# A change to a kernel

A Trainium2 kernel in raw Bass for eight cores. Each change is traced through the code before it is run; then its result is given, and at the end why.

## The inputs

From the reference program:

~~~python
kernel_name = 'mk_prb_d1_jaxref_2048_f175f1'
def setup_inputs(seed: int = 0):
    np.random.seed(seed)
    _w = jnp.asarray
    def _L0_attn_setup():
        import jax, jax.numpy as jnp
        import numpy as np
        D_MODEL = 2048
        D_INNER = 4096
        LN_EPS = 1e-05
        key = jax.random.key(seed)
        k1, k2, k3, k4 = jax.random.split(key, 4)
        B, S = (2, 4096)
        x = jax.random.normal(k1, (B, S, D_MODEL), dtype=jnp.float32)
        gamma = jnp.ones((D_MODEL,), dtype=jnp.float32)
        beta = jnp.zeros((D_MODEL,), dtype=jnp.float32)
        W_in = jax.random.normal(k2, (2 * D_INNER, D_MODEL), dtype=jnp.float32) * 0.02
        W_out = jax.random.normal(k3, (D_MODEL, D_INNER), dtype=jnp.float32) * 0.02
        dt_min, dt_max = (0.001, 0.1)
        dt = jax.random.uniform(k4, (D_INNER,), dtype=jnp.float32) * (dt_max - dt_min) + dt_min
        return {'x': x, 'gamma': gamma, 'beta': beta, 'W_in': W_in, 'W_out': W_out, 'dt': dt}
    _L0_attn_in = _L0_attn_setup()
    def _L0_ffn_setup():
        import jax, jax.numpy as jnp
        import numpy as np
        ZERO_POINT = 128.0
        def _dequant(wq, scale):
            return (wq.astype(jnp.float32) - ZERO_POINT) * scale[:, None]
        key = jax.random.key(seed)
        ks = jax.random.split(key, 7)
        H, I = (2048, 8192)
        B, S = (2, 2048)
        hidden_state = jax.random.normal(ks[0], (B, S, H), dtype=jnp.float32)
        gate_w = jax.random.randint(ks[1], (I, H), 0, 256, dtype=jnp.int32)
        up_w = jax.random.randint(ks[2], (I, H), 0, 256, dtype=jnp.int32)
        down_w = jax.random.randint(ks[3], (H, I), 0, 256, dtype=jnp.int32)
        gate_scale = jax.random.uniform(ks[4], (I,), dtype=jnp.float32) * 0.02
        up_scale = jax.random.uniform(ks[5], (I,), dtype=jnp.float32) * 0.02
        down_scale = jax.random.uniform(ks[6], (H,), dtype=jnp.float32) * 0.02
        return {'hidden_state': hidden_state, 'gate_w': gate_w, 'gate_scale': gate_scale, 'up_w': up_w, 'up_scale': up_scale, 'down_w': down_w, 'down_scale': down_scale}
    _L0_ffn_in = _L0_ffn_setup()
    _d = {
        "L0_attn_x": _L0_attn_in["x"],
        "L0_attn_gamma": _L0_attn_in["gamma"],
        "L0_attn_beta": _L0_attn_in["beta"],
        "L0_attn_W_in": _L0_attn_in["W_in"],
        "L0_attn_W_out": _L0_attn_in["W_out"],
        "L0_attn_dt": _L0_attn_in["dt"],
        "L0_ffn_gate_w": _L0_ffn_in["gate_w"],
        "L0_ffn_gate_scale": _L0_ffn_in["gate_scale"],
        "L0_ffn_up_w": _L0_ffn_in["up_w"],
        "L0_ffn_up_scale": _L0_ffn_in["up_scale"],
        "L0_ffn_down_w": _L0_ffn_in["down_w"],
        "L0_ffn_down_scale": _L0_ffn_in["down_scale"],
    }
    _x0 = _d["L0_attn_x"]
    _d["L0_attn_x"] = jax.random.normal(jax.random.fold_in(jax.random.key(seed), 1), (16, 2048, 2048), dtype=_x0.dtype)
    del _x0
    return _d
~~~

## The kernel

This version passes the check below. Parts that the changes do not touch are left out, as marked.

~~~python
import numpy as np
from contextlib import ExitStack
import concourse.bass as bass
import concourse.mybir as mybir
import concourse.bass_utils as _bu
from concourse.bass_utils import run_bass_kernel_spmd
_orig_run_command = _bu.run_command
def _run_command_ldwopt(argv, **kwargs):
    argv = [a.replace("--enable-ldw-opt=false", "--enable-ldw-opt=true")
            if isinstance(a, str) else a for a in argv]
    return _orig_run_command(argv, **kwargs)
if _bu.run_command is not _run_command_ldwopt:
    _bu.run_command = _run_command_ldwopt
F32 = mybir.dt.float32
BF16 = mybir.dt.bfloat16
I32 = mybir.dt.int32
AF = mybir.ActivationFunctionType
ALU = mybir.AluOpType
AX = mybir.AxisListType
D = 2048
DI = 4096
II = 8192
TPC = 4096
TILE = 1024
NT = TPC // TILE
EPS = 1e-5
H = 512
BANK = {5: 0, 3: 0, 6: 0, 2: 1, 4: 1, 7: 1, 1: 2}
FIRST = (2, 5, 1)
ORDER = (2, 5, 1, 4, 3, 7, 6)
R_W = 7
R_RAW = 3
SEQ = []
# ... lines 34 to 45 left out
NG = len(SEQ)
GI = {g: i for i, g in enumerate(SEQ)}
PROD = []
# ... lines 49 to 59 left out
NM = len(PROD)
STEPS = []
# ... lines 62 to 69 left out
IDX = {pm: i + 1 for i, pm in enumerate(PROD)}
UNITS = [g for g in SEQ if g[0] in "zgpu" or g[2] % 2 == 0]
NU = len(UNITS)
ND = sum(g[0] == "d" for g in UNITS)
D_OF = {u: sum(g[0] == "d" for g in UNITS[:u]) for u in range(NU)}
def loaded(t, u):
    kind, _, hc = UNITS[u]
    return kind == "d" and (t > 1 or (t == 1 and hc < 4))
def stored(t, u):
    kind, _, hc = UNITS[u]
    return kind == "d" and ((t == 0 and hc < 4) or (t == 1 and hc >= 4))
def both_groups(u):
    gi = GI[UNITS[u]]
    return sorted([(gi, m) for m in ORDER] + [(gi + 1, m) for m in ORDER], key=IDX.get)
def slots_of(t):
    out = []
    for u, (kind, n, hc) in enumerate(UNITS):
        gi = GI[(kind, n, hc)]
        for j, m in enumerate(ORDER):
            if loaded(t, u):
                out.append((u, both_groups(u)[2 * j:2 * j + 2], j))
            elif kind in "bd":
                out.append((u, [(gi, m), (gi + 1, m)], j))
            else:
                out.append((u, [(gi, m)], j))
    return sorted(out, key=lambda x: IDX[x[1][0]])
SLOTS = [s + (t,) for t in range(NT) for s in slots_of(t)]
NSLOT = len(SLOTS) // NT
SLOT_OF = {(t,) + pm: (place, h) for _, pms, place, t in SLOTS for h, pm in enumerate(pms)}
FREE, S_BEFORE, V_UPTO, A_UPTO, S_UPTO = [], [], [], [], []
PIECE = {}
# ... lines 101 to 109 left out
    elif _pms[0][1] in (3, 4):
# ... lines 111 to 121 left out
FORMED = [(t, u) for t in range(NT) for u in range(NU) if not loaded(t, u)]
F_OF = {tu: f for f, tu in enumerate(FORMED)}
U_SLOTS = {}
for _n, _s in enumerate(SLOTS):
    U_SLOTS.setdefault((_s[3], _s[0]), []).append(_n)
U_FIRST = {tu: min(ns) for tu, ns in U_SLOTS.items()}
U_LAST = {tu: max(ns) for tu, ns in U_SLOTS.items()}
INT_UPTO = []
# ... lines 130 to 133 left out
def counts(kinds):
    out, n = [], 0
    for g in SEQ:
        n += g[0] in kinds
        out.append(n)
    return out
N_AC = counts("zgpu")
N_L = counts("bd")
N_D = counts("d")
N_ZP = counts("zp")
N_O = counts("gubd")
N_GU = counts("gu")
N_G = counts("g")
FIRST_LOAD = {}
for _n, _s in enumerate(SLOTS):
    if loaded(_s[3], _s[0]):
        FIRST_LOAD.setdefault(_s[3], _n)
def upto(table, G):
    t, gi = divmod(G, NG)
    return table[-1] * t + table[gi]
def kind_of(G):
    return SEQ[G % NG][0]
def mdone(G, m):
    t, gi = divmod(G, NG)
    return t * NM + IDX[(gi, m)]
def build():
    nc = bass.Bass("TRN2", target_bir_lowering=False)
    x_td = nc.dram_tensor("x_td", [TPC, D], F32, kind="ExternalInput")
    x_dt = nc.dram_tensor("x_dt", [D, TILE], F32, kind="ExternalInput")
    x_ln = nc.dram_tensor("x_ln", [NT - 1, 32, 128, 512], F32, kind="ExternalInput")
    w_a = nc.dram_tensor("w_a", [32, 128, 4096], F32, kind="ExternalInput")
    w_b = nc.dram_tensor("w_b", [16, 128, 4096], F32, kind="ExternalInput")
    w_c = nc.dram_tensor("w_c", [64, 128, 4096], I32, kind="ExternalInput")
    w_d = nc.dram_tensor("w_d", [32, 128, 4096], I32, kind="ExternalInput")
    gamma_pm = nc.dram_tensor("gamma_pm", [128, 16], F32, kind="ExternalInput")
    beta_pm = nc.dram_tensor("beta_pm", [128, 16], F32, kind="ExternalInput")
    sg_pm = nc.dram_tensor("sg_pm", [128, 64], F32, kind="ExternalInput")
    su_pm = nc.dram_tensor("su_pm", [128, 64], F32, kind="ExternalInput")
    sd_pm = nc.dram_tensor("sd_pm", [128, 16], F32, kind="ExternalInput")
    dt_pm = nc.dram_tensor("dt_pm", [128, 32], F32, kind="ExternalInput")
    out_dt = nc.dram_tensor("out_dt", [D, TPC], F32, kind="ExternalOutput")
    w_scr = nc.dram_tensor("w_scr", [ND, 128, 14, H], BF16)
    x_scr = nc.dram_tensor("x_scr", [NT, 2, 4, 128, 4096], BF16)
    base_scr = nc.dram_tensor("base_scr", [NT, 16, 128, TILE], F32)
    rows_scr = nc.dram_tensor("rows_scr", [NT, 4, 3, 2, 128], F32)
    st = ExitStack()
    with st:
        def sem(name):
            return st.enter_context(nc.semaphore(name))
        def sems(name, n):
            return [sem(f"{name}{j}") for j in range(n)]
        def sb(name, shape, dt_):
            return st.enter_context(nc.sbuf_tensor(name, shape, dt_))
# ... lines 187 to 198 left out
        a_rows = sem("a_rows")
        a_rs = sem("a_rs")
        v_mu = sem("v_mu")
        p_mu = sem("p_mu")
# ... lines 203 to 205 left out
        a_aff = sem("a_aff")
        g_stg = sem("g_stg")
        g_base = sem("g_base")
        s_st = sem("s_st")
        v_bst = sem("v_bst")
# ... lines 211 to 234 left out
        g_u = sem("g_u")
        v_v = sem("v_v")
        a_v = sem("a_v")
        a_y2 = sem("a_y2")
        a_x2 = sem("a_x2")
        v_y2 = sem("v_y2")
        v_x2 = sem("v_x2")
        v_y3 = sem("v_y3")
        v_x3 = sem("v_x3")
        g_a = sem("g_a")
        a_sg = sem("a_sg")
        v_clip = sem("v_clip")
# ... lines 247 to 255 left out
        X = sb("X", [128, 7 * 4096], BF16)
        acc = sb("acc", [128, 16 * TILE], F32)
        hop = sb("hop", [128, 4 * 7 * H], BF16)
        W = sb("W", [128, R_W * 1024], BF16)
        raw = sb("raw", [128, R_RAW * 4096], BF16)
        T = sb("T", [128, 4 * H], F32)
        sgb = sb("sgb", [128, 4 * H], BF16)
        LN = sb("LN", [128, 2304], F32)
        psx = st.enter_context(nc.psum_tensor("psx", [128, H], F32))
        ps = [st.enter_context(nc.psum_tensor(f"ps{s}", [128, 3 * H], F32)) for s in range(2)]
        ln_row = LN[:, 0:768]
        ln_x = LN[:, 768:1280]
        ln_n = LN[:, 1280:1792]
        ln_o = [LN[:, 1792:2048].bitcast(BF16), LN[:, 2048:2304].bitcast(BF16)]
        st_buf = LN[:, 768:1792]
        bst = LN[:, 1792:1984]
        mv = LN[:, 1984:2000]
        st3 = LN[:, 2000:2024]
        ve = LN[:, 2024:2032]
        nt_ = LN[:, 2032:2040]
        def xt_chunk(c):
            src = X[:, c * 4096:(c + 1) * 4096] if c < 7 else hop[:, 0:4096]
            return src.bitcast(F32)
        x2t = [hop[:, 0:4096].bitcast(F32), hop[:, 4096:8192].bitcast(F32)]
        rs_row = hop[:, 10240:14336].bitcast(F32)
        stage = [LN[:, 512:768].bitcast(BF16), LN[:, 2048:2304].bitcast(BF16)]
        mup = LN[0:96, 0:512].bitcast(BF16)
        mu96 = sgb[:, 1024:1792]
        frac = LN[:, 2040:2041].bitcast(BF16)[:, 0:1]
        ident = sgb[:, 512:640]
        ones = sgb[:, 640:768]
        sp3 = [sgb[:, 768 + 32 * i:768 + 32 * i + 24] for i in range(3)]
        rem = sgb[:, 864:912].bitcast(F32)
        dsp = [sgb[:, 912 + 2 * i:914 + 2 * i] for i in range(3)]
        row_t = LN[0:24, 2048:2176]
        ident_n = LN[:, 0:64].bitcast(BF16)
        ones_n = LN[:, 64:128].bitcast(BF16)
        sp3_n = [LN[:, 128 + 16 * i:144 + 16 * i].bitcast(BF16)[:, 0:24] for i in range(3)]
        rem_n = LN[:, 176:200]
        def srow(r, h):
            j = 2 * r + h
            return ps[j // 3][:, (j % 3) * H:(j % 3 + 1) * H]
        def half(buf, h):
            return buf.rearrange("p (k n) -> p k n", k=2)[:, :, h * H:(h + 1) * H]
        def piece0(i):
            return i // 4, i // 2 % 2, i % 2
        def both(row):
            return row.unsqueeze(1).broadcast_to([128, 2, H])
        XB = (2, 6, 7, 5)
        def xsum(m, c):
            return 4 * (1, 4, 3, 7, 6).index(m) + c + 1
        def xop(m, kt, n=1):
            return X[:, (m - 1) * 4096 + kt * H:(m - 1) * 4096 + (kt + n) * H]
        def hopm(q, m):
            o = (q * 7 + m - 1) * H
            return hop[:, o:o + H]
        def bank(G, m):
            b = BANK[m]
            return ps[G % 2][:, b * H:(b + 1) * H]
        def tmp(G, j):
            o = ((G % 2) * 2 + j) * H
            return T[:, o:o + H]
        def accq(hc, r, c):
            o = (hc + 8 * r) * TILE + c * H
            return acc[:, o:o + H]
        def blk4(j):
            return sgb[:, j * H:(j + 1) * H]
        def wslot(N):
            place = SLOTS[N][2]
            return W[:, place * 1024:(place + 1) * 1024]
        def rawb(f, b):
            o = (f % R_RAW) * 4096 + b * 1024
            return raw[:, o:o + 1024]
        def pair_of(G):
            return upto(N_GU, G) - (kind_of(G) in "gu")
        def pe(e):
            e.wait_ge(g_id, 2)
# ... lines 333 to 339 left out
            for r in range(3):
                for c in range(8):
                    for i in range(3):
                        mm = e.matmul(srow(r, c // 4)[:, (c % 4) * 128:(c % 4 + 1) * 128],
                                      sp3[i][:, r * 8 + c:r * 8 + c + 1].broadcast_to([128, 128]), ident,
                                      start=(i == 0), stop=(i == 2), skip_group_check=True)
# ... lines 346 to 355 left out
            def turn_rows(t):
                e.wait_ge(g_id, 2 * t + 4)
                e.wait_ge(v_sp, t + 2)
                for i in range(3):
                    mm = e.matmul(psx[0:24, 0:128], sp3_n[i], ident_n, start=(i == 0), stop=(i == 2),
                                  skip_group_check=True)
                mm.then_inc(p_rows, 1)
            for t in range(NT):
                for gi, m, k0, k1 in STEPS:
                    kind, n, hc = SEQ[gi]
                    G = NG * t + gi
                    nk = 8 if kind in "zgpu" else 4
                    if kind == "z" and n == 15 and m == 2 and t + 1 < NT:
                        turn_rows(t)
# ... lines 370 to 396 left out
                    elif m == 1 and G >= 2:
                        e.wait_ge(v_v, G - 1)
                    elif m == 4:
                        e.wait_ge(a_s2, G + 1)
                    elif m == 3 and kind in "zgpu":
                        e.wait_ge(v_u, upto(N_AC, G))
                    elif m == 3:
                        e.wait_ge(a_s5, upto(N_L, G))
                    elif m == 7 and kind in "zp":
                        e.wait_ge(a_y2, upto(N_ZP, G))
                    elif m == 7:
                        e.wait_ge(v_y2, upto(N_O, G))
                    elif m == 6 and kind in "zp":
                        e.wait_ge(a_x2, upto(N_ZP, G))
                    elif m == 6:
                        e.wait_ge(v_x2, upto(N_O, G))
                    w0 = ring * 1024 + part * H
                    if t == 0 and kind == "b" and n == 0 and m in (4, 3):
# ... lines 415 to 418 left out
                    for kt in range(k0, k1):
                        mov = xop(m, kt) if kind in "zgpu" else hopm(kt, m)
                        mm = e.matmul(bank(G, m), W[:, w0 + kt * 128:w0 + (kt + 1) * 128], mov,
                                      start=(kt == 0 and m in FIRST), stop=(kt == nk - 1),
# ... lines 423 to 425 left out
        def sp(e):
# ... lines 427 to 430 left out
            for kp in range(8):
                for k in (kp, kp + 8):
                    e.dma_start(acc[:, k * TILE:(k + 1) * TILE],
                                x_dt[k * 128:(k + 1) * 128, :]).then_inc(s_xd[kp], 16)
            def store_rows(t):
                e.wait_ge(a_rows, t)
                for r in range(3):
                    e.dma_start(rows_scr[t][:, r].rearrange("s h n -> h s n"),
                                row_t[r * 8:(r + 1) * 8, :]).then_inc(s_rows, 16)
            def store_piece(i):
                kp, k2, h = piece0(i)
                e.wait_ge(g_stg, i + 1)
                e.dma_start(x_scr[0, 1][2 * k2 + h][:, kp * H:(kp + 1) * H], stage[i % 2]).then_inc(s_stg[i % 2], 16)
            for i in range(16):
                store_piece(i)
            def store_slot(N):
                u, pms, place, _ = SLOTS[N]
                e.wait_ge(v_fill, V_UPTO[N])
                e.wait_ge(a_fill, A_UPTO[N])
                i, j = (both_groups(u).index(pm) for pm in pms)
                e.dma_start(w_scr[D_OF[u]][:, i:j + 1:j - i],
                            wslot(N).rearrange("p (h n) -> p h n", h=2)).then_inc(s_wst[place], 16)
            def load_slot(N):
                u, pms, place, _ = SLOTS[N]
                e.wait_ge(p_m, FREE[N])
                if S_BEFORE[N]:
                    e.wait_ge(s_wst[place], 16 * S_BEFORE[N])
                i = both_groups(u).index(pms[0])
                e.dma_start(wslot(N).rearrange("p (h n) -> p h n", h=2),
                            w_scr[D_OF[u]][:, i:i + 2]).then_inc(s_wl[place], 16)
            X_AT = {(1, 2): 0, (1, 1): 1, (1, 3): 2, (2, 2): 3, (3, 2): 4, (3, 1): 5, (4, 2): 6, (4, 1): 7}
            def load_x(t, which, last, i):
                j = (0, 3, 2, 1)[i // 2]
                m, k = XB[j], i % 2
                e.wait_ge(p_m, mdone(last, m))
                e.dma_start(xop(m, 4 * k, 4), x_scr[t, which][j][:, k * 2048:(k + 1) * 2048]).then_inc(s_x[j], 16)
            def store_out(t, hc):
                e.wait_ge(g_a, 2 * upto(N_L, NG * t + GI[("d", 7, hc)]))
                for r in range(2):
                    k = hc + 8 * r
                    e.dma_start(out_dt[k * 128:(k + 1) * 128, t * TILE:(t + 1) * TILE],
                                acc[:, k * TILE:(k + 1) * TILE]).then_inc(s_ost[hc], 16)
            def load_base(t, hc):
                e.wait_ge(s_ost[hc], 32 * t)
                for r in range(2):
                    k = hc + 8 * r
                    e.dma_start(acc[:, k * TILE:(k + 1) * TILE], base_scr[t, k]).then_inc(s_base[hc], 16)
            def load_stat(t, i):
                if i:
                    e.wait_ge(v_bst, 32 * (t + 1) + 2 * i)
                r0 = (t + 1) * TILE + (i // 2) * 128
                e.dma_start(st_buf, x_td[r0:r0 + 128, (i % 2) * 1024:(i % 2 + 1) * 1024]).then_inc(s_st, 16)
            def load_ln(t, c):
                LU = 32 * t + c
                e.wait_ge(s_lb, 32 * LU)
                if c % 8 == 0:
                    e.wait_ge(g_n2, LU)
                    e.dma_start(ln_row, rows_scr[t + 1, c // 8].rearrange("r h n -> (r h n)")
                                .partition_broadcast(128)).then_inc(s_lnx, 16)
                e.dma_start(ln_x, x_ln[t, c]).then_inc(s_lnx, 16)
            def store_ln(t, c, which):
                sbk, kp = divmod(c, 8)
                e.wait_ge(a_lo[which], 32 * t + c + 1)
                o = kp * H + sbk * 128
                e.dma_start(x_scr[t + 1, which][:, :, o:o + 128].rearrange("j p n -> p j n"),
                            ln_o[which].rearrange("p (j n) -> p j n", j=4)).then_inc(s_lo[which], 16)
            def store_base(t, c):
                sbk, kp = divmod(c, 8)
                e.wait_ge(g_lb, 32 * t + c + 1)
                dst = base_scr[t + 1].rearrange("(k2 k) p (h s n) -> k p k2 h s n", k2=2, h=2, s=4)
                src = ln_x.rearrange("p (k h n) -> p k h n", k=2, h=2)
                for k2 in range(2):
                    e.dma_start(dst[kp, :, k2, :, sbk, :], src[:, k2]).then_inc(s_lb, 16)
            def gi_of(kind, n):
                return 2 * n + (kind == "g")
            nxt_st = nxt_ld = 0
            for t in range(NT):
                more = t + 1 < NT
                for i, (gi, m) in enumerate(PROD):
                    kind, n, hc = SEQ[gi]
                    while nxt_ld < len(SLOTS) and FREE[nxt_ld] <= NM * t + i:
                        u, _, _, tl = SLOTS[nxt_ld]
                        if loaded(tl, u):
                            if nxt_ld == FIRST_LOAD[tl]:
                                for r in range(R_W):
                                    e.wait_ge(s_wst[r], 16 * max(S_UPTO[x] for x in range(tl * NSLOT)
                                                                 if SLOTS[x][2] == r))
                            load_slot(nxt_ld)
                        nxt_ld += 1
                    while nxt_st < len(SLOTS) and FREE[nxt_st] + 3 <= NM * t + i:
                        u, _, _, tl = SLOTS[nxt_st]
                        if stored(tl, u):
                            store_slot(nxt_st)
                        nxt_st += 1
                    if t == 0 and i < 16:
                        store_piece(16 + i)
                    if kind == "b" and n == 3 and (hc, m) in X_AT:
                        if t == 0 and (hc, m) == (1, 2):
                            for j in range(2):
                                e.wait_ge(s_stg[j], 16 * 16)
                        load_x(t, 1, NG * t + GI[("g", 15, 0)], X_AT[hc, m])
                    elif kind == "d" and n == 7 and more and (hc, m) in X_AT:
                        if (hc, m) == (1, 2):
                            e.wait_ge(s_lo[0], 16 * 32 * (t + 1))
                            e.wait_ge(s_lo[1], 16 * 32 * (t + 1))
                            e.wait_ge(s_lb, 32 * 32 * (t + 1))
                        load_x(t + 1, 0, NG * t + GI[("u", 31, 0)], X_AT[hc, m])
                    if m == 2:
# ... lines 539 to 547 left out
                        if kind == "d" and n == 7:
                            if not more and hc >= 2:
                                store_out(t, hc - 2)
                            elif more and hc >= 4:
# ... lines 552 to 570 left out
        def pool(e):
            def load_raw(f):
                t, u = FORMED[f]
                kind, n, hc = UNITS[u]
                if f >= R_RAW:
                    tp, up = FORMED[f - R_RAW]
                    e.wait_ge(v_fill, V_UPTO[U_LAST[tp, up]])
                    e.wait_ge(a_fill, A_UPTO[U_LAST[tp, up]])
                if kind in "zg":
                    src = w_a[2 * n + (kind == "g")]
                elif kind in "pu":
                    src = w_c[2 * n + (kind == "u")]
                elif kind == "b":
                    src = w_b[4 * n + hc // 2]
                else:
                    src = w_d[4 * n + hc // 2]
                r = f % R_RAW
                e.dma_start(raw[:, r * 4096:(r + 1) * 4096], src).then_inc(s_raw[r], 16)
            def identity(n, to, ones):
                e.memset(ones, 1.0).then_inc(g_id, 1)
                e.wait_ge(g_id, 2 * n + 1)
                e.affine_select(to, ones, [[-1, 128]], ALU.is_equal, 0.0, base=0,
                                channel_multiplier=1).then_inc(g_id, 1)
# ... lines 594 to 598 left out
            def ln_part1(t, c):
                LU = 32 * t + c
# ... lines 601 to 607 left out
                e.wait_ge(g_sub, LU + 1)
                e.tensor_tensor(n2, n2, rs.unsqueeze(1).broadcast_to([128, 2, 256]), ALU.mult).then_inc(g_n1, 1)
                e.wait_ge(g_n1, LU + 1)
                e.tensor_tensor(ln_x, ln_x, ln_n, ALU.add).then_inc(g_lb, 1)
            def ln_part2(t, c):
                LU = 32 * t + c
                n2 = ln_n.rearrange("p (k n) -> p k n", k=2)
                e.wait_ge(a_lo[1], LU + 1)
                e.tensor_tensor(n2, n2, ln_row[:, 512:768].unsqueeze(1).broadcast_to([128, 2, 256]),
                                ALU.mult).then_inc(g_n2, 1)
            def start_piece(i):
                kp, k2, h = piece0(i)
                x = acc[:, (kp + 8 * k2) * TILE + h * H:(kp + 8 * k2) * TILE + (h + 1) * H]
                e.wait_ge(a_rs, 4)
                e.wait_ge(v_sub, 2 * kp + h + 1)
                if i >= 2:
                    e.wait_ge(s_stg[i % 2], 16 * (i // 2))
                e.tensor_tensor(stage[i % 2], x, rs_row[:, h * H:(h + 1) * H], ALU.mult).then_inc(g_stg, 1)
                e.wait_ge(v_xr, 2 * kp + h + 1)
                e.wait_ge(g_stg, i + 1)
                e.tensor_tensor(x, x, rs_row[:, TILE + h * H:TILE + (h + 1) * H], ALU.mult).then_inc(g_base, 1)
            for i in range(16):
                start_piece(i)
            nxt = R_RAW
            for t in range(NT):
                more = t + 1 < NT
                for i, (gi, m) in enumerate(PROD):
                    kind, n, hc = SEQ[gi]
                    G = NG * t + gi
                    while nxt < len(FORMED):
                        tp, up = FORMED[nxt - R_RAW]
                        if FREE[U_LAST[tp, up]] + 2 > NM * t + i:
                            break
                        if (kind, n) in (("b", 3), ("d", 7)) and hc < 3 and UNITS[FORMED[nxt][1]][0] in "zgpu":
                            break
                        load_raw(nxt)
                        nxt += 1
                    if t == 0 and i < 16:
                        start_piece(16 + i)
                    if m == 3 and kind == "z" and n == 12 and more:
                        if t == 0:
                            e.wait_ge(p_m, mdone(GI[("b", 0, 7)], 3))
                        identity(t + 1, ident_n, ones_n)
                    elif m == 2 and kind == "p" and more and n:
                        ln_part1(t, n)
                    elif m == 2 and kind == "u" and more and n == 0:
                        ln_part1(t, 0)
                        ln_part2(t, 0)
                    elif m == 2 and kind == "u" and more:
                        ln_part2(t, n)
                    elif m == 5 and kind in "bd":
                        e.wait_ge(a_s5, upto(N_L, G))
                        e.tensor_tensor(tmp(G, 0), tmp(G, 0), tmp(G, 1), ALU.add).then_inc(g_u, 1)
                    elif m in (7, 6) and kind in "bd":
                        if kind == "b":
                            e.wait_ge(v_v, G + 1)
                            v0 = v1 = tmp(G, 1)
                        else:
                            e.wait_ge(a_v, 2 * upto(N_D, G))
                            v0, v1 = tmp(G, 0), tmp(G, 1)
                        if m == 7:
                            e.wait_ge(v_y3, G + 1)
                            a, v = accq(hc, 0, 0), v0
                        else:
                            e.wait_ge(v_x3, G + 1)
                            a, v = accq(hc, 1, 1), v1
                        e.tensor_tensor(a, a, v, ALU.add).then_inc(g_a, 1)
        def act(e):
            e.dma_start(dtw[:, :], dt_pm[:, :]).then_inc(s_dtl, 16)
            for c in range(1, 8, 2):
                e.dma_start(xt_chunk(c), x_td[c * 128:(c + 1) * 128, :]).then_inc(s_xt[c], 16)
            e.wait_ge(v_dt, 2)
            e.activation(dtw[:, :], dtw[:, :], AF.Exp, bias=dts[:, 2:3], scale=-1.0).then_inc(a_dt, 1)
            def root(n):
                e.wait_ge(v_var, n + 1)
                t3 = st3[:, 8:16] if n % 2 == 0 else st3[:, 16:24]
                e.activation(t3, ve[:, :], AF.Sqrt).then_inc(a_sqrt, 1)
            root(0)
            root(1)
            e.wait_ge(s_cst, 80)
            e.wait_ge(p_rows, 1)
            for one in range(2):
                for h in range(2):
                    o = one * TILE + h * H
                    e.activation(rs_row[:, o:o + H], srow(1, h), AF.Copy, bias=float(one)).then_inc(a_rs, 1)
            for kp in range(8):
                for h in range(2):
                    e.wait_ge(v_xr, 2 * kp + h + 1)
                    for k2 in range(2):
                        k = kp + 8 * k2
                        o = k2 * TILE + h * H
                        e.activation(xop(XB[2 * k2 + h], kp), x2t[kp % 2][:, o:o + H], AF.Identity,
                                     bias=bet[:, k:k + 1], scale=gam[:, k:k + 1]).then_inc(a_aff, 1)
                if kp in (1, 3):
                    h = kp // 2
                    e.wait_ge(p_mu, h + 1)
                    e.activation(mup[:, h * H:(h + 1) * H], psx[0:96, :], AF.Copy).then_inc(a_mu, 1)
            def ln_cast(t, c):
                LU = 32 * t + c
                e.wait_ge(g_n1, LU + 1)
                if LU:
                    e.wait_ge(s_lo[1], 16 * LU)
                e.activation(ln_o[1], ln_n, AF.Copy).then_inc(a_lo[1], 1)
            def ln_affine(t, c):
                LU = 32 * t + c
                e.wait_ge(g_n2, LU + 1)
                if LU:
                    e.wait_ge(s_lo[0], 16 * LU)
                for k2 in range(2):
                    k = c % 8 + 8 * k2
                    ins = e.activation(ln_o[0][:, k2 * 256:(k2 + 1) * 256], ln_n[:, k2 * 256:(k2 + 1) * 256],
                                       AF.Identity, bias=bet[:, k:k + 1], scale=gam[:, k:k + 1])
                ins.then_inc(a_lo[0], 1)
            nf = 0
            nc_ = 0
            def a_fills(upto_m):
                nonlocal nf
                while nf < len(SLOTS) and FREE[nf] <= upto_m:
                    u, pms, _, t = SLOTS[nf]
                    if not loaded(t, u) and pms[0][1] in (3, 4):
                        piece(nf, t, u, pms[0][1])
                    nf += 1
            def piece(N, t, u, m):
                f = F_OF[(t, u)]
                e.wait_ge(s_raw[f % R_RAW], 16 * (f // R_RAW + 1))
                if FREE[N]:
                    e.wait_ge(p_m, FREE[N])
                if S_BEFORE[N]:
                    e.wait_ge(s_wst[SLOTS[N][2]], 16 * S_BEFORE[N])
                src = rawb(f, 0 if m == 3 else 3)
                dst = wslot(N)
                if UNITS[u][0] in "zgb":
                    e.activation(dst, src, AF.Copy).then_inc(a_fill, 1)
                else:
                    e.wait_ge(a_conv, 2 * INT_UPTO[f])
                    e.activation(dst, src, AF.Copy, bias=-128.0 if m == 3 else 128.0).then_inc(a_fill, 1)
            def conv(upto_m):
                nonlocal nc_
                while nc_ < len(FORMED):
                    t, u = FORMED[nc_]
                    if FREE[U_FIRST[t, u]] - 1 > upto_m:
                        break
                    if UNITS[u][0] in "pud":
                        e.wait_ge(s_raw[nc_ % R_RAW], 16 * (nc_ // R_RAW + 1))
                        for b in (3, 1):
                            e.activation(rawb(nc_, b), rawb(nc_, b), AF.Copy, bias=-256.0).then_inc(a_conv, 1)
                    nc_ += 1
            for t in range(NT):
                for i, (gi, m) in enumerate(PROD):
                    kind, n, hc = SEQ[gi]
                    G = NG * t + gi
                    P = pair_of(G) if kind in "zgpu" else 0
                    s0 = 1.0 if kind == "z" else sgc[:, n:n + 1]
                    s1 = 1.0 if kind == "z" else sgc[:, n + 32:n + 33]
                    sd0, sd1 = sdc[:, hc:hc + 1], sdc[:, hc + 8:hc + 9]
                    if m == 2:
                        if G >= 2 and kind_of(G - 2) in "gu":
                            e.wait_ge(v_h, 7 * upto(N_GU, G - 2))
                        elif G >= 2 and kind_of(G - 2) in "bd":
                            e.wait_ge(g_a, 2 * upto(N_L, G - 2))
                        elif G >= 2:
                            e.wait_ge(a_sg, 2 * upto(N_ZP, G - 2))
                        e.wait_ge(p_m, mdone(G, 2))
                        e.activation(tmp(G, 0), bank(G, 2), AF.Copy).then_inc(a_s2, 1)
                    elif m == 5 and kind in "bd":
                        e.wait_ge(p_m, mdone(G, 5))
                        e.activation(tmp(G, 1), bank(G, 5), AF.Copy).then_inc(a_s5, 1)
                    elif m == 7 and kind == "d":
                        e.wait_ge(v_v, G + 1)
                        e.activation(tmp(G, 0), tmp(G, 1), AF.Copy, scale=sd0).then_inc(a_v, 1)
                        e.wait_ge(a_v, 2 * upto(N_D, G) - 1)
                        e.activation(tmp(G, 1), tmp(G, 1), AF.Copy, scale=sd1).then_inc(a_v, 1)
                    elif m == 4 and kind in "zp":
                        e.wait_ge(v_h, 7 * P)
                        e.wait_ge(p_m, mdone(G, 4))
                        e.activation(blk4(1), bank(G, 4), AF.Silu, scale=s1).then_inc(a_y2, 1)
                    elif m == 3 and kind in "zp":
                        e.wait_ge(p_m, mdone(G, 3))
# ... lines 786 to 792 left out
                    elif kind == "g" and m in (4, 3, 7, 6):
                        if m == 4:
                            e.wait_ge(v_y2, upto(N_O, G))
                            buf = hopm(n % 4, 7)
                        elif m == 3:
                            e.wait_ge(v_x2, upto(N_O, G))
                            buf = hopm(n % 4, 6)
                        elif m == 7:
                            e.wait_ge(v_clip, 2 * upto(N_G, G) - 1)
                            buf = tmp(G, 1)
                        else:
                            e.wait_ge(v_clip, 2 * upto(N_G, G))
                            buf = tmp(G, 0)
                        e.activation(buf, buf, AF.Silu).then_inc(a_sc, 1)
                    if kind == "g" and m == 3 and n in (12, 13) and t + 1 < NT:
                        root(2 * (t + 1) + n - 12)
                    elif kind == "z" and m == 1 and n == 15 and t + 1 < NT:
                        e.wait_ge(p_rows, t + 2)
                        e.activation(row_t, psx[0:24, 0:128], AF.Copy).then_inc(a_rows, 1)
                    elif kind == "p" and m == 3 and n and t + 1 < NT:
                        ln_cast(t, n)
                    elif kind == "u" and m == 3 and t + 1 < NT:
                        if n == 0:
                            ln_cast(t, 0)
                        ln_affine(t, n)
                    conv(NM * t + i)
                    a_fills(NM * t + i)
        def dve(e):
            def newton(rsb, veb):
                e.reciprocal(rsb, rsb)
                e.drain()
                e.tensor_mul(nt_[:, :], rsb, rsb)
                e.drain()
                e.tensor_mul(nt_[:, :], nt_[:, :], veb)
                e.drain()
                e.tensor_scalar(nt_[:, :], nt_[:, :], -0.5, 1.5, ALU.mult, ALU.add)
                e.drain()
                e.tensor_mul(rsb, rsb, nt_[:, :])
                e.drain()
# ... lines 832 to 834 left out
            def stats1(n):
                e.wait_ge(v_bst, 32 * (n + 1))
                for c in range(8):
                    e.bn_aggr(mv[:, 2 * c:2 * c + 2], bst[:, c * 24:(c + 1) * 24])
                e.drain()
                e.tensor_scalar(ve[:, :], var, EPS, None, ALU.add).then_inc(v_var, 1)
            def stats2(n):
                e.wait_ge(a_sqrt, 2 * n + 1)
                newton(rs_, ve[:, :])
                e.tensor_mul(ve[:, :], rs_, rs_)
                e.drain()
                e.tensor_mul(ve[:, :], ve[:, :], var)
                e.drain()
                e.tensor_scalar(ve[:, :], ve[:, :], EPS, None, ALU.add).then_inc(v_var, 1)
            def stats3(n):
                e.wait_ge(a_sqrt, 2 * n + 2)
                newton(r2_, ve[:, :])
                e.tensor_copy(mu_, mean)
            def split(parts, left, src):
                e.drain()
                e.tensor_copy(parts[0], src)
                e.drain()
                e.tensor_tensor(left, src, parts[0], ALU.subtract)
                e.drain()
                e.tensor_copy(parts[1], left)
                e.drain()
                e.tensor_tensor(left, left, parts[1], ALU.subtract)
                e.drain()
                return e.tensor_copy(parts[2], left)
# ... lines 864 to 875 left out
            e.drain()
            e.tensor_scalar(dtw[:, :], dtw[:, :], dts[:, 3:4], None, ALU.mult)
            for c in range(8):
                e.wait_ge(s_xt[c], 16)
# ... lines 880 to 892 left out
            nfill = 0
            def fills(upto_m):
                nonlocal nfill
                while nfill < len(SLOTS) and FREE[nfill] <= upto_m:
                    u, pms, _, t = SLOTS[nfill]
                    if not loaded(t, u) and pms[0][1] not in (3, 4):
                        piece(nfill, t, u, pms[0][1])
                    nfill += 1
            def piece(N, t, u, m):
# ... lines 902 to 906 left out
                if FREE[N]:
                    e.wait_ge(p_m, FREE[N])
                if S_BEFORE[N]:
                    e.wait_ge(s_wst[SLOTS[N][2]], 16 * S_BEFORE[N])
# ... lines 911 to 923 left out
            for kp in range(8):
                e.wait_ge(s_xd[kp], 32)
                xk = acc.rearrange("p (k2 k n) -> p k2 k n", k2=2, k=8)[:, :, kp, :]
                for h in range(2):
                    xh = xk[:, :, h * H:(h + 1) * H]
                    e.tensor_tensor(xh, xh, both(srow(0, h)), ALU.subtract).then_inc(v_sub, 1)
                if kp >= 2:
                    e.wait_ge(a_aff, 4 * (kp - 1))
                for h in range(2):
                    e.wait_ge(v_sub, 2 * kp + h + 1)
                    e.tensor_tensor(half(x2t[kp % 2], h), xk[:, :, h * H:(h + 1) * H], both(srow(2, h)),
                                    ALU.mult).then_inc(v_xr, 1)
            def x_sum(s, j):
                m, c = (1, 4, 3, 7, 6)[j // 4], j % 4
                def x(op):
                    return xop(op, 2 * c, 2)
# ... lines 940 to 963 left out
            def take(kind, col, a, p):
                if kind == "b":
                    return e.tensor_tensor(a, p, a, ALU.add)
                return e.scalar_tensor_tensor(a, p, sdc[:, col:col + 1], a, ALU.mult, ALU.add)
            def stat(t, i):
                c, hf = divmod(i, 2)
                e.wait_ge(s_st, 16 * (16 * t + i + 1))
                for j in range(2):
                    o = (c * 4 + 2 * hf + j) * 6
                    e.bn_stats(bst[:, o:o + 6], st_buf[:, j * 512:(j + 1) * 512]).then_inc(v_bst, 1)
            for t in range(NT):
                more = t + 1 < NT
                for i, (gi, m) in enumerate(PROD):
                    kind, n, hc = SEQ[gi]
                    G = NG * t + gi
                    if kind in "zgpu":
                        fills(NM * t + i - 1)
                    elif m in (2, 5, 7, 1):
                        fills(NM * t + i)
                    A, B = tmp(G, 0), tmp(G, 1)
                    if kind in "bd":
                        a11, a12, a21, a22 = (accq(hc, r, c) for r in range(2) for c in range(2))
                        L = upto(N_L, G)
                        if kind == "b" and n == 0 and m == 2:
                            if t:
                                e.wait_ge(s_base[hc], 32 * t)
                            else:
                                e.wait_ge(g_base, 4 * (hc + 1))
                        if m == 4:
                            e.wait_ge(p_m, mdone(G, 4))
                            take(kind, hc + 8, a21, bank(G, 4)).then_inc(v_y2, 1)
                        elif m == 3:
# ... lines 996 to 998 left out
                            e.wait_ge(p_m, mdone(G, 1))
                            e.tensor_tensor(B, bank(G, 1), A, ALU.subtract).then_inc(v_v, 1)
                        elif m == 7:
                            if L > 8:
                                e.wait_ge(g_a, 2 * (L - 8) - 1)
                            e.wait_ge(p_m, mdone(G, 7))
                            take(kind, hc, a11, bank(G, 7)).then_inc(v_y3, 1)
                        elif m == 6:
                            if L > 8:
                                e.wait_ge(g_a, 2 * (L - 8))
                            e.wait_ge(p_m, mdone(G, 6))
                            take(kind, hc + 8, a22, bank(G, 6)).then_inc(v_x3, 1)
                        if hc >= 3 and m in (2, 5) and (kind == "b" and n == 3 or
                                                        kind == "d" and n == 7 and more):
                            x_sum(2 * t + (1 if kind == "b" else 2), 2 * (hc - 3) + (m == 5))
                        continue
                    P = pair_of(G)
                    q = n % 4
                    c0 = 4 * (upto(N_G, G) - 1)
                    h0 = 7 * P
                    z12, z21, z22, z11 = (blk4(j) for j in range(4))
# ... lines 1020 to 1024 left out
                        w0 = dtw[:, n:n + 1] if kind == "g" else suc[:, n:n + 1]
                        w1 = dtw[:, n + 16:n + 17] if kind == "g" else suc[:, n + 32:n + 33]
                    if m == 5:
                        e.wait_ge(a_s2, G + 1)
                        e.wait_ge(p_m, mdone(G, 5))
                        e.tensor_tensor(A, bank(G, 5), A, ALU.add).then_inc(v_u, 1)
                    elif m == 1:
                        e.wait_ge(v_u, upto(N_AC, G))
                        e.wait_ge(p_m, mdone(G, 1))
                        e.tensor_tensor(A, bank(G, 1), A, ALU.subtract).then_inc(v_v, 1)
                    elif m == 4:
                        if kind == "g":
                            if t == 0 and n == 2:
                                e.wait_ge(g_base, 32)
                            e.wait_ge(p_m, mdone(G, 4))
                            e.tensor_scalar(h21, bank(G, 4), 15.0, -15.0, ALU.min, ALU.max).then_inc(v_y2, 1)
                        elif kind == "u":
                            e.wait_ge(a_y2, P + 1)
                            e.wait_ge(p_m, mdone(G, 4))
                            e.scalar_tensor_tensor(h21, bank(G, 4), w1, z21, ALU.mult, ALU.mult).then_inc(v_y2, 1)
                    elif m == 3:
                        if kind == "g":
                            e.wait_ge(p_m, mdone(G, 3))
                            e.tensor_scalar(h12, bank(G, 3), 15.0, -15.0, ALU.min, ALU.max).then_inc(v_x2, 1)
                        elif kind == "u":
                            e.wait_ge(a_x2, P + 1)
                            e.wait_ge(p_m, mdone(G, 3))
                            e.scalar_tensor_tensor(h12, bank(G, 3), w0, z12, ALU.mult, ALU.mult).then_inc(v_x2, 1)
                    elif m == 7:
                        e.wait_ge(v_v, G + 1)
                        e.wait_ge(p_m, mdone(G, 7))
                        e.tensor_tensor(B, bank(G, 7), A, ALU.add).then_inc(v_y3, 1)
                        if kind == "g":
# ... lines 1058 to 1060 left out
                            e.wait_ge(a_y2, P + 1)
                            e.scalar_tensor_tensor(h21, h21, w1, z21, ALU.mult, ALU.mult)
                            e.wait_ge(a_x2, P + 1)
                            e.scalar_tensor_tensor(h12, h12, w0, z12, ALU.mult, ALU.mult)
                            e.wait_ge(a_sc, c0 + 3)
                            e.wait_ge(a_sg, 2 * P + 1)
                            e.scalar_tensor_tensor(h11, B, w0, z11, ALU.mult, ALU.mult).then_inc(v_h, 1)
                        elif kind == "u":
                            e.wait_ge(v_y3, G + 1)
                            e.wait_ge(a_sg, 2 * P + 1)
                            e.scalar_tensor_tensor(h11, B, w0, z11, ALU.mult, ALU.mult).then_inc(v_h, 1)
                    elif m == 6:
                        e.wait_ge(p_m, mdone(G, 6))
                        e.tensor_tensor(A, bank(G, 6), A, ALU.add).then_inc(v_x3, 1)
                        if kind == "g":
# ... lines 1076 to 1078 left out
                            e.wait_ge(a_sg, 2 * P + 2)
                            e.scalar_tensor_tensor(h22, A, w1, z22, ALU.mult, ALU.mult).then_inc(v_h, 1)
                        elif kind == "u":
                            e.wait_ge(v_x3, G + 1)
                            e.wait_ge(a_sg, 2 * P + 2)
                            e.scalar_tensor_tensor(h22, A, w1, z22, ALU.mult, ALU.mult).then_inc(v_h, 1)
                        if kind in "gu":
                            e.wait_ge(v_h, h0 + 2)
# ... lines 1087 to 1113 left out
_CACHE = {}
def _pairs(w, m_half, k_half, kts):
    rows, cols = w.shape
    a = w.reshape(2, m_half // 128, 128, 2, k_half // (128 * kts), kts, 128)
    return np.ascontiguousarray(a.transpose(1, 4, 6, 0, 3, 5, 2))
# ... lines 1119 to 1131 left out
    def two_rows(a):
        hc, ne = a.shape[:2]
        a = a.reshape(hc // 2, 2, ne, 128, 4, 512).transpose(2, 0, 3, 4, 1, 5)
        return np.ascontiguousarray(a).reshape(ne * hc // 2, 128, 4096)
    def cols(v):
        return np.ascontiguousarray(np.asarray(v, f32).reshape(-1, 128).T)
# ... lines 1138 to 1160 left out
def kernel(**inputs):
    in_maps = _prep(inputs)
    if "nc" not in _CACHE:
        _CACHE["nc"] = build()
    res = run_bass_kernel_spmd(_CACHE["nc"], in_maps, core_ids=list(range(8)))
    parts = []
    for c in range(8):
        o = np.asarray(res.results[c]["out_dt"], np.float32)
        parts.append(np.ascontiguousarray(o.T).reshape(2, 2048, 2048))
    return np.concatenate(parts, axis=0)
~~~

## The check

Each version is built for the chip and then run in the instruction-level simulator with its race detector on. The run must end, and the outputs must be finite and agree with the reference within bounds. A version can fail by a data race, a semaphore race, a deadlock, NaN or inf, wrong values, a read of memory that it has not written, or a refusal by the build. The simulator fills memory that was never written with NaN and refuses most reads of bytes that still belong to an earlier tile.

## Change 1, to the kernel above

~~~diff
--- before.py
+++ after.py
@@ -277,7 +277,7 @@
             src = X[:, c * 4096:(c + 1) * 4096] if c < 7 else hop[:, 0:4096]
             return src.bitcast(F32)
         x2t = [hop[:, 0:4096].bitcast(F32), hop[:, 4096:8192].bitcast(F32)]
-        rs_row = hop[:, 10240:14336].bitcast(F32)
+        rs_row = [hop[:, 12288:14336].bitcast(F32), LN[:, 768:1792]]
         stage = [LN[:, 512:768].bitcast(BF16), LN[:, 2048:2304].bitcast(BF16)]
         mup = LN[0:96, 0:512].bitcast(BF16)
         mu96 = sgb[:, 1024:1792]
@@ -478,6 +478,8 @@
             def load_stat(t, i):
                 if i:
                     e.wait_ge(v_bst, 32 * (t + 1) + 2 * i)
+                elif t == 0:
+                    e.wait_ge(g_base, 32)
                 r0 = (t + 1) * TILE + (i // 2) * 128
                 e.dma_start(st_buf, x_td[r0:r0 + 128, (i % 2) * 1024:(i % 2 + 1) * 1024]).then_inc(s_st, 16)
             def load_ln(t, c):
@@ -522,8 +524,8 @@
                         if stored(tl, u):
                             store_slot(nxt_st)
                         nxt_st += 1
-                    if t == 0 and i < 16:
-                        store_piece(16 + i)
+                    if t == 0 and i < 32 and i % 2:
+                        store_piece(16 + i // 2)
                     if kind == "b" and n == 3 and (hc, m) in X_AT:
                         if t == 0 and (hc, m) == (1, 2):
                             for j in range(2):
@@ -622,10 +624,10 @@
                 e.wait_ge(v_sub, 2 * kp + h + 1)
                 if i >= 2:
                     e.wait_ge(s_stg[i % 2], 16 * (i // 2))
-                e.tensor_tensor(stage[i % 2], x, rs_row[:, h * H:(h + 1) * H], ALU.mult).then_inc(g_stg, 1)
+                e.tensor_tensor(stage[i % 2], x, rs_row[0][:, h * H:(h + 1) * H], ALU.mult).then_inc(g_stg, 1)
                 e.wait_ge(v_xr, 2 * kp + h + 1)
                 e.wait_ge(g_stg, i + 1)
-                e.tensor_tensor(x, x, rs_row[:, TILE + h * H:TILE + (h + 1) * H], ALU.mult).then_inc(g_base, 1)
+                e.tensor_tensor(x, x, rs_row[1][:, h * H:(h + 1) * H], ALU.mult).then_inc(g_base, 1)
             for i in range(16):
                 start_piece(i)
             nxt = R_RAW
@@ -642,8 +644,8 @@
                             break
                         load_raw(nxt)
                         nxt += 1
-                    if t == 0 and i < 16:
-                        start_piece(16 + i)
+                    if t == 0 and i < 32 and i % 2 == 0:
+                        start_piece(16 + i // 2)
                     if m == 3 and kind == "z" and n == 12 and more:
                         if t == 0:
                             e.wait_ge(p_m, mdone(GI[("b", 0, 7)], 3))
@@ -663,7 +665,7 @@
                             e.wait_ge(v_v, G + 1)
                             v0 = v1 = tmp(G, 1)
                         else:
-                            e.wait_ge(a_v, 2 * upto(N_D, G))
+                            e.wait_ge(a_v, 2 * upto(N_D, G) - (m == 7))
                             v0, v1 = tmp(G, 0), tmp(G, 1)
                         if m == 7:
                             e.wait_ge(v_y3, G + 1)
@@ -688,8 +690,7 @@
             e.wait_ge(p_rows, 1)
             for one in range(2):
                 for h in range(2):
-                    o = one * TILE + h * H
-                    e.activation(rs_row[:, o:o + H], srow(1, h), AF.Copy, bias=float(one)).then_inc(a_rs, 1)
+                    e.activation(rs_row[one][:, h * H:(h + 1) * H], srow(1, h), AF.Copy, bias=float(one)).then_inc(a_rs, 1)
             for kp in range(8):
                 for h in range(2):
                     e.wait_ge(v_xr, 2 * kp + h + 1)
@@ -745,7 +746,7 @@
                 nonlocal nc_
                 while nc_ < len(FORMED):
                     t, u = FORMED[nc_]
-                    if FREE[U_FIRST[t, u]] - 1 > upto_m:
+                    if FREE[U_FIRST[t, u]] - 6 > upto_m:
                         break
                     if UNITS[u][0] in "pud":
                         e.wait_ge(s_raw[nc_ % R_RAW], 16 * (nc_ // R_RAW + 1))
@@ -763,13 +764,17 @@
                     if m == 2:
                         if G >= 2 and kind_of(G - 2) in "gu":
                             e.wait_ge(v_h, 7 * upto(N_GU, G - 2))
-                        elif G >= 2 and kind_of(G - 2) in "bd":
-                            e.wait_ge(g_a, 2 * upto(N_L, G - 2))
+                        elif G >= 2 and kind_of(G - 2) == "d":
+                            e.wait_ge(g_a, 2 * upto(N_L, G - 2) - 1)
+                        elif G >= 2 and kind_of(G - 2) == "b":
+                            e.wait_ge(v_v, G - 1)
                         elif G >= 2:
                             e.wait_ge(a_sg, 2 * upto(N_ZP, G - 2))
                         e.wait_ge(p_m, mdone(G, 2))
                         e.activation(tmp(G, 0), bank(G, 2), AF.Copy).then_inc(a_s2, 1)
                     elif m == 5 and kind in "bd":
+                        if G >= 2 and kind_of(G - 2) in "bd":
+                            e.wait_ge(g_a, 2 * upto(N_L, G - 2))
                         e.wait_ge(p_m, mdone(G, 5))
                         e.activation(tmp(G, 1), bank(G, 5), AF.Copy).then_inc(a_s5, 1)
                     elif m == 7 and kind == "d":
@@ -816,7 +821,8 @@
                             ln_cast(t, 0)
                         ln_affine(t, n)
                     conv(NM * t + i)
-                    a_fills(NM * t + i)
+                    if kind in "zgpu" or m not in (2, 5):
+                        a_fills(NM * t + i)
         def dve(e):
             def newton(rsb, veb):
                 e.reciprocal(rsb, rsb)
@@ -1034,7 +1040,7 @@
                         e.tensor_tensor(A, bank(G, 1), A, ALU.subtract).then_inc(v_v, 1)
                     elif m == 4:
                         if kind == "g":
-                            if t == 0 and n == 2:
+                            if t == 0 and n == 3:
                                 e.wait_ge(g_base, 32)
                             e.wait_ge(p_m, mdone(G, 4))
                             e.tensor_scalar(h21, bank(G, 4), 15.0, -15.0, ALU.min, ALU.max).then_inc(v_y2, 1)
~~~

### Trace

1. Hunks in order.
   - `rs_row` becomes two views: `hop[:, 12288:14336]` and `LN[:, 768:1792]`.
   - `load_stat(0,0)` gains `g_base >= 32`.
   - SP `store_piece(16+...)` moves to odd steps below 32, and Pool `start_piece` to even steps below 32.
   - Both multiplies use the new `rs_row` views.
   - Pool's `a_v` wait drops by one for m=7.
   - ACT writes `rs_row` in the new places.
   - `conv` looks ahead 6 instead of 1.
   - ACT m=2 waits `g_a` 2L-1 after a d group and `v_v` G-1 after a b group. ACT m=5 in b/d waits `g_a` 2L if G-2 is b or d.
   - `a_fills` is skipped at m=2 and m=5 of b/d.
   - The DVE wait on `g_base` moves from g n=2 to g n=3.

2. Space for `rs_row`. Each view needs 1024 fp32. The hop view has 2048 bf16, which is 1024 fp32, and ends at 14336 = 4*7*512. The LN view has 1024 columns. Both are SBUF, so ACT may write them and Pool may read them. Writer: `e.activation(rs_row[one][:, h * H:(h + 1) * H], srow(1, h), ...)`, four increments of `a_rs`. Reader: `e.wait_ge(a_rs, 4)`. The values are written before they are read.

3. Does anything overwrite the hop view too early? `hopm(3, m)` starts at (21+m-1)*512: m=4 at 12288, m=7 at 13824. Slots of q=2 end at 10752, below the view. The first q=3 write is g n=3 at m=4, now behind `if t == 0 and n == 3: e.wait_ge(g_base, 32)`. `x2t` ends at 8192. That closes the hop side.

4. The LN view covers `st_buf`, `ln_x` and `ln_n`. `stage` uses 512:768 and 2048:2304, `mup` 0:512, `bst` 1792:1984; all are disjoint from it. The first printed load into `st_buf` is `load_stat(0,0)`, which now waits for all 32 base multiplies. Later loads follow it on SP behind `v_bst`. The overwrite is ordered.

5. Could that new wait deadlock SP? `g_base` 32 needs piece 31, whose stage wait is `s_stg[1] >= 16*15`, so piece 29 must be stored; SP does that at i=27. A `load_stat(0,0)` before i=27 would be a cycle. Its call site is in an omitted part of SP's code, so this stays undecided.

6. Pieces themselves. Pool starts 16 at i=0 and 31 at i=30; SP stores 16 at i=1 and 31 at i=31. Piece 18 (i=4) needs piece 16 stored (SP i=1). SP waits `g_stg` i+1 for a piece Pool starts one step earlier. b n=0 waits `g_base` 4*(hc+1), and `load_x(0,1)` waits 16*16 on each stage semaphore, 16 pieces each. The counts match.

7. `conv` six products ahead. For ordinary 7-slot units, FREE of the last slot of f-3 is about FREE_first(f) - 11, and Pool loads f two later, at -9. ACT converts at -6, after its own fills at -15. Around u n=0 Pool stops at m=2 for `a_lo[1]`, which ACT gives at m=3, six steps on. The loads needed by then include u1; its predecessor p0 has its last FREE near s-3, so the load comes near s-1, before the stall. The conversion still waits for `s_raw`. No cycle shows in the printed lines. The exact FREE table is omitted.

8. `a_fills` skipped at two of the seven steps of b/d. The skipped fills run at the next step that is neither m=2 nor m=5. DVE already fills only at `m in (2, 5, 7, 1)` there. The ring frees a place one unit ahead, so a fill that is one or two steps late still precedes its use.

9. Pool `a_v` at m=7: the first ACT copy writes `tmp(G,0)` and gives 2N-1, and Pool then reads only `tmp(G,0)`. At m=6 it waits for 2N before reading `tmp(G,1)`. Both data reads are covered.

10. ACT overwrites `tmp(G,0)` at m=2. If G-2 is d, the last reader is Pool's m=7 add, count 2L-1. If G-2 is b, Pool reads only `tmp(G-2,1)` (`v0 = v1 = tmp(G, 1)`), and A is last read by DVE's `e.tensor_tensor(B, bank(G, 1), A, ALU.subtract).then_inc(v_v, 1)`, count G-1. Buffer A is ordered in both cases.

11. Buffer B, `tmp(G,1)`, lost the wait at m=2. For b/d groups ACT writes it at m=5 and now waits `g_a` 2L first. Who writes B when G is z, g, p or u? DVE at m=7: `e.tensor_tensor(B, bank(G, 7), A, ALU.add).then_inc(v_y3, 1)`, behind only `v_v` G+1 and `p_m`. The new m=5 wait has `kind in "bd"` and does not run there.

12. Take G as the first z group after a b block and G-2 as b with hc=6. Both share parity and so the same B. Pool's m=7 and m=6 adds of hc=6 read B after `v_y3`/`v_x3`. Before the change, ACT m=2 of G waited `g_a` 2L, `a_s2` carried it to DVE m=5, and DVE order to m=7. Now ACT waits `v_v`, which fires before Pool's adds.

13. Does another path bring Pool's adds to DVE m=7?
    - Printed PE waits use semaphores such as `v_v`, `a_s2`, `v_u`, `a_y2` and `v_x2`; none names `g_a`. Some PE lines for m=2 and m=5 are omitted.
    - DVE in the b block waits only for `2 * (L - 8)`, eight groups back.
    - Through `raw`: with s0 the start of G, hc=6's m=6 is near s0-8. The next unit's raw was loaded during hc=4 and the one after during hc=6, both earlier. The load after those is consumed well after DVE m=7.
    - Pool's layer-norm work belongs to p and u, and its identity to z n=12, so this z group gets nothing from them.

    No printed path closes it.

14. The d block has the same hole. `g_a` 2L-1 covers the m=7 add only; the m=6 add reads `tmp(G-2,1)`, and the following zgpu group's DVE m=7 writes it. Pool and DVE are separate engines that synchronise only by semaphores, as the Trainium skill's architecture page says, so the program gap of about 13 products gives no order.

15. Weighing. The SP wait of step 5 could hang, but only if an unseen call comes early. The B overwrite follows from printed lines and recurs after every b block: an unordered DVE write against a Pool read of SBUF. The detector needs no unlucky timing to see it. The remaining doubt is a wait hidden in the omitted PE or DVE lines. The forecast is a data race on `T`.

Verdict before the run: it fails with a data race (chance of passing: 17 in 100).

### Result

The version failed with a data race.

~~~text
RaceCondition: Single-core race (core 0)
WRITE(T) without proper synchronization with prior op READ(T) which is Pool instruction #109, but this WRITE is only synchronized with Pool instructions through #107.
Prior Instruction I-84533 :  PL TensorTensor out=[dt.float32@acc_set+14848:[[16384, 128], [1, 512]]] in=[dt.float32@acc_set+14848:[[16384, 128], [1, 512]], dt.float32@T_set+1536:[[2048, 128], [1, 512]]] op=AluOpType.add  update:S[g_a]++1
Current Instruction I-44430 : DVE TensorTensor out=[dt.float32@T_set+1536:[[2048, 128], [1, 512]]] in=[dt.float32@ps1_set+512:[[1536, 128], [1, 512]], dt.float32@T_set+1024:[[2048, 128], [1, 512]]] op=AluOpType.add  update:S[v_y3]++1
~~~

## Trying a fix

Steps 11 and 12 found this. `acc`+14848 is `accq(6, 1, 1)`, read with `T`+1536, odd-parity B, by Pool's m=6 add #109. DVE's `v_y3` write knows Pool only through #107. The repair restores the lost `g_a` wait at DVE's m=7, covering b and d.

~~~diff
--- before.py
+++ after.py
@@ -1060,4 +1060,6 @@
                         e.wait_ge(v_v, G + 1)
                         e.wait_ge(p_m, mdone(G, 7))
+                        if G >= 2 and kind_of(G - 2) in "bd":
+                            e.wait_ge(g_a, 2 * upto(N_L, G - 2))
                         e.tensor_tensor(B, bank(G, 7), A, ALU.add).then_inc(v_y3, 1)
                         if kind == "g":
~~~

The wait counts both Pool adds of G-2, so B is free before DVE writes it, after b and d blocks alike. The old ACT wait asked for the same count earlier, and those adds need only earlier DVE products, so no new cycle is expected. Left-out lines and the wider `conv` look-ahead may still hide a later fault, but the printed orderings hold, so a pass is likelier. Chance of passing: 82 in 100.

The patched version passed the check.

The pass confirms that ordering DVE's m=7 write behind both Pool adds clears the race; the patched version was not run on a chip. The patch cures the fault and keeps every hunk, giving up only DVE's freedom to run ahead of those adds. The forecast's "those adds need only earlier DVE products" is false. In d groups the adds also wait for ACT's copies through `a_v`, and in both kinds they queue on Pool behind the same group's m=5 add, which waits for ACT's `a_s5`. No hunk was tested alone.

## Why change 1 failed

The deciding rule is that engines are ordered only by semaphores, which comes from the Trainium skill's architecture page. Before the change, ACT's m=2 wait for `g_a` 2L ran in every group kind after a b or d group; `a_s2` carried it to DVE's m=5, and DVE's program order to m=7. A chip is exposed too: a late Pool add would read overwritten data (not run).

The trace in hindsight. Steps 11 and 12 decided it, down to hc=6; step 13 looked for another path and found none. Step 13 missed one candidate: DVE's m=1 product of hc=7 reads the sum that Pool's m=5 add of hc=7 writes, so DVE has to be ordered behind that add. If the products ran strictly one group at a time, that add would follow #109 on Pool and close the race. The message says that DVE knows Pool only through #107, so the left-out `PROD` cannot have that plain order here, and step 13's "near s0-8" is unsupported. Step 10's "Pool reads only `tmp(G-2,1)`" is false as written: it fits the adds at m=7 and m=6, but at m=5 Pool reads and writes `tmp(G-2,0)`. Buffer A is still safe, because DVE's m=1 subtraction reads the result of that add and so comes after it. Step 12's "first z group" rests on the unprinted `SEQ`; the message fixes only a z/g/p/u group of odd parity. Steps 7 and 8 rest on the left-out `FREE` and `PROD` code, as do step 13's raw-load times. Step 14's d case is suggested by the count 2L-1, but it depends on the left-out product order as well and no message names it; the repair covers it. Step 5's possible second fault, an early `load_stat(0,0)`, stands unchanged in the patched version, so the simulator pass clears it there, along with the doubts about `conv` and `a_fills`.

To carry over. When a buffer-reuse wait is split between two writers or moved to a later instruction, list for every group kind which engine next writes each buffer, and check that the wait still reaches that writer where the moved line is conditional.
